# A change to a kernel

A Trainium2 kernel in Tile for eight cores. Each change is traced through the code before it is run; then its result is given, and at the end why.

## The inputs

From the reference program:

~~~python
kernel_name = 'mk_macaron_d1_jaxref_r2_fcdcc5'
_drawn_inputs = setup_float32
def setup_float32(seed: int=0):
    np.random.seed(seed)
    _w = jnp.asarray
    def _L0_attn_setup():
        import jax, jax.numpy as jnp
        import numpy as np
        import math
        B, T, D, H = (2, 1024, 512, 16)
        DH = D // H
        def _rope_tensor(t, dh):
            pos = jnp.arange(t, dtype=jnp.float32)
            angles = pos[:, None] / 10000.0 ** (jnp.arange(0, dh, 2, dtype=jnp.float32) / dh)
            rope = jnp.stack([jnp.cos(angles), jnp.sin(angles)], axis=-1).reshape(t, dh)
            return rope
        def _rotate(x):
            return jnp.stack([-x[..., 1::2], x[..., 0::2]], axis=-1).reshape(x.shape)
        key = jax.random.key(0)
        k1, k2, k3 = jax.random.split(key, 3)
        x = jax.random.normal(k1, (B, T, D), dtype=jnp.float32)
        Wqkv = jax.random.normal(k2, (3 * D, D), dtype=jnp.float32) * 0.02
        bqkv = jnp.zeros((3 * D,), dtype=jnp.float32)
        Wproj = jax.random.normal(k3, (D, D), dtype=jnp.float32) * 0.02
        bproj = jnp.zeros((D,), dtype=jnp.float32)
        return {'x': x, 'Wqkv': Wqkv, 'bqkv': bqkv, 'Wproj': Wproj, 'bproj': bproj}
    _L0_attn_in = _L0_attn_setup()
    def _L0_ffn_setup():
        import jax, jax.numpy as jnp
        import numpy as np
        D_MODEL = 512
        M = 64
        INNER = 16
        key = jax.random.key(0)
        ks = jax.random.split(key, 9)
        def init(k, shape, fan_in):
            bound = 1.0 / np.sqrt(fan_in)
            return jax.random.uniform(k, shape, jnp.float32, -bound, bound)
        x = jax.random.normal(ks[0], (16, 2048, D_MODEL), dtype=jnp.float32)
        Win = init(ks[1], (D_MODEL, M), D_MODEL)
        bin_ = init(ks[2], (M,), D_MODEL)
        W1 = init(ks[3], (M, INNER), 1)
        b1 = init(ks[4], (M, INNER), 1)
        W2 = init(ks[5], (M, INNER), INNER)
        b2 = init(ks[6], (M,), INNER)
        Wout = init(ks[7], (M, D_MODEL), M)
        bout = init(ks[8], (D_MODEL,), M)
        return {'x': x, 'Win': Win, 'bin_': bin_, 'W1': W1, 'b1': b1, 'W2': W2, 'b2': b2, 'Wout': Wout, 'bout': bout}
    _L0_ffn_in = _L0_ffn_setup()
    _d = {'L0_attn_x': _L0_attn_in['x'], 'L0_attn_Wqkv': _L0_attn_in['Wqkv'], 'L0_attn_bqkv': _L0_attn_in['bqkv'], 'L0_attn_Wproj': _L0_attn_in['Wproj'], 'L0_attn_bproj': _L0_attn_in['bproj'], 'L0_ffn_Win': _L0_ffn_in['Win'], 'L0_ffn_bin_': _L0_ffn_in['bin_'], 'L0_ffn_W1': _L0_ffn_in['W1'], 'L0_ffn_b1': _L0_ffn_in['b1'], 'L0_ffn_W2': _L0_ffn_in['W2'], 'L0_ffn_b2': _L0_ffn_in['b2'], 'L0_ffn_Wout': _L0_ffn_in['Wout'], 'L0_ffn_bout': _L0_ffn_in['bout']}
    _x0 = _d['L0_attn_x']
    _d['L0_attn_x'] = jax.random.normal(jax.random.fold_in(jax.random.key(0), 1), (4, 2048, 512), dtype=_x0.dtype)
    del _x0
    return _d
def setup_float32(seed=0):
    import zlib
    import numpy as np
    out = dict(_drawn_inputs(seed))
    spreads = {'L0_attn_bqkv': (0.0, 0.1), 'L0_attn_bproj': (0.0, 0.1)}
    factors = {'L0_ffn_bin_': 8.0}
    for name, (base, spread) in spreads.items():
        noise = np.random.default_rng([zlib.crc32(name.encode()), seed]).standard_normal(out[name].shape)
        drawn = base * np.exp(spread * noise) if base else spread * noise
        out[name] = jnp.asarray(drawn.astype(out[name].dtype))
    for name, factor in factors.items():
        out[name] = (out[name] * factor).astype(out[name].dtype)
    return out
def setup_inputs():
    return {k: jnp.asarray(v).astype(jnp.bfloat16) for k, v in setup_float32(0).items()}
~~~

## The kernel

This version passes the check below. Parts that the changes do not touch are left out, as marked.

~~~python
import ml_dtypes
import numpy as np
from concourse import mybir
from concourse.libnrt import (
    TRN2_NUM_CORES_PER_NODE,
    PhysicalAddress,
    get_dma_mask_from_physical,
    logical_to_physical_core_id,
)
F32 = mybir.dt.float32
BF16 = mybir.dt.bfloat16
ACT = mybir.ActivationFunctionType
OP = mybir.AluOpType
POOL = mybir.EngineType.Pool
D = 512
H = 16
DH = 32
NG = 4
NQ = 4
CW = 256
LT = 1024
VW = 33
S_BUFS = 3
W_BUFS = 1
LOW = 2.0 ** -60
LEAD = 5
def input_shard_spec():
    return {"L0_attn_x": (("core_a", "core_b"), None, None)}
def _tables():
# ... lines 30 to 34 left out
    for r in range(2):
# ... lines 36 to 38 left out
        rope[r, :, 0] = np.tile(tab, (4, 1))
        rope[r, :, 1] = np.tile(1.0 - tab, (4, 1))
        own = (i[:, None] <= i[None, :]).astype(np.float32)
        other = np.full((64, 64), float(r))
# ... lines 43 to 60 left out
def kernel(tc, ins, outs):
# ... lines 62 to 72 left out
    with ExitStack() as es:
        cp = es.enter_context(tc.sbuf_pool(name="cp", bufs=1))
        wp = es.enter_context(tc.sbuf_pool(name="wp", bufs=2))
# ... lines 76 to 78 left out
        krecv = [cp.tile([128, NG, CW], BF16, name=f"krecv{q}") for q in range(NQ)]
        vE = [cp.tile([128, 2, H * VW], BF16, name=f"vE{q}") for q in range(NQ)]
        vO = [cp.tile([128, 2, H * VW], BF16, name=f"vO{q}") for q in range(NQ)]
        recv = [
            nc.dram_tensor(f"recv{q}", [4, 512, D], BF16)[:, :, :] for q in range(NQ)
        ]
        shared = [t[:] for t in (*krecv, *vE, *vO)] + recv
        cc = es.enter_context(
            tc.collective(
                replica_groups=[list(range(8))], shared_outs=shared, sems=2 * NQ
            )
        )
        pid = nc.sync.partition_id()
        r = pid % 2
        const = cp.tile([128, 3, 128], BF16, name="const")
        ident, rotp, onesrow = const[:, 0, :], const[:, 1, :], const[:, 2, :]
        xv = x_in[0].rearrange("(n a w i) d -> w a i n d", n=2 * NQ, a=2, w=2, i=64)
        xall = cp.tile([128, NQ, 2, D], BF16, name="xall")
        xt = [xall[:, q] for q in range(NQ)]
        win = cp.tile([128, 4, 128], BF16, name="win")
        w1 = cp.tile([64, 16], BF16, name="w1")
        w2r = cp.tile([8, 128], BF16, name="w2r")
        brow = ep.tile([1, 1792], BF16, name="brow")
        exw = cp.tile([128, 8 * 128], BF16, name="exw")
        gw = cp.tile([128, 8, 128], BF16, name="gw")
        wout = cp.tile([128, D], BF16, name="wout")
        bprow = cp.tile([128, D], BF16, name="bprow")
        wq_sb = ep.tile([128, 12, D], BF16, name="wq_sb")
        wpr_sb = ep.tile([128, 4, D], BF16, name="wpr_sb")
        rope = cp.tile([128, 2, LT], BF16, name="rope")
        mask = cp.tile([128, 2, 64], BF16, name="mask")
        eps = cp.tile([128, 1], F32, name="eps")
        def load_x(lo, hi):
            for a in range(2):
                nc.sync.dma_start(
                    out=xall[64 * a : 64 * a + 64].rearrange("p q j d -> p (q j) d")[
                        :, 2 * lo : 2 * hi
                    ],
                    in_=xv[bass_ds(r, 1), a, :, 2 * lo : 2 * hi].rearrange(
                        "w i n d -> (w i) n d"
                    ),
                )
# ... lines 121 to 162 left out
        causal = cp.tile([128, 2, 512], BF16, name="causal")
# ... lines 164 to 179 left out
        early = [True]
        flip = [0]
        late = {}
        def bank(dt=F32):
            n = 512 if dt == F32 else 1024
            if not late:
                return ps_e.tile([128, n], dt, name="wk")[:]
            if early[0]:
                return late["s"].tile([128, 2 * n], dt, name="sc")[:, 0:n]
            return late["p"].tile([128, n], dt, name="wk")[:]
        def evac(dst, src):
            if early[0]:
                flip[0] += 1
            if early[0] and flip[0] % 2:
                nc.scalar.copy(dst, src)
            else:
                nc.vector.tensor_copy(dst, src)
        bias_f = cp.tile([128, 2], F32, name="bias_f")
        bias_s, bias_g = bias_f[:, 0:1], bias_f[:, 1:2]
        w2c = cp.tile([128, 8], BF16, name="w2c")
        bqk = cp.tile([128, 2, NG], F32, name="bqk")
        bv = cp.tile([128, H, DH], BF16, name="bv")
        wt = cp.tile([128, 3, 4, D], BF16, name="wt")
        wpt = cp.tile([128, 4, D], BF16, name="wpt")
        def small_weights():
# ... lines 205 to 211 left out
            w2p = ps_e.tile([128, 1024], BF16, name="wk")
# ... lines 213 to 268 left out
        def transpose_wproj():
            for kd in range(4):
                p = bank(BF16)
                for k in range(4):
                    nc.tensor.transpose(
                        p[:, 128 * k : 128 * k + 128],
                        wpr_sb[:, k, 128 * kd : 128 * kd + 128],
                        ident,
                    )
                evac(wpt[:, kd, :], p[:, 0:512])
                yield True
        def stats(src):
            st = wp.tile([128, 2, 6], F32, name="st")
            mv = wp.tile([128, 2, 2], F32, name="mv")
            rs = wp.tile([128, 2], F32, name="rs")
            def tile(j):
                nc.vector.bn_stats(st[:, j], src[:, j])
                nc.vector.bn_aggr(mv[:, j], st[:, j])
            return tile, mv, rs
        def layernorm_t(src, xT, sts=None):
            if sts is None:
                sts = stats(src)
                sts[0](0)
                sts[0](1)
            _, mv, rs = sts
            yield False
            nc.scalar.activation(rs[:], mv[:, :, 1], ACT.Ln, bias=eps[:])
            nc.scalar.activation(rs[:], rs[:], ACT.Exp, scale=-0.5)
            yield False
            xh = wp.tile([128, 2, D], BF16, name="xh")
            for j in range(2):
                if early[0] and j:
                    nb = wp.tile([128, 1], F32, name="nb")
                    nc.vector.scalar_tensor_tensor(
                        nb[:], mv[:, j, 0:1], -1.0, rs[:, j : j + 1],
                        op0=OP.mult, op1=OP.mult,
                    )
                    nc.scalar.activation(
                        xh[:, j], src[:, j], ACT.Identity, bias=nb[:],
                        scale=rs[:, j : j + 1],
                    )
                else:
                    nc.vector.tensor_scalar(
                        xh[:, j], src[:, j], mv[:, j, 0:1], rs[:, j : j + 1],
                        op0=OP.subtract, op1=OP.mult,
                    )
            yield False
            yield from transposed(xh, xT)
        def transposed(xh, xT):
            p = None
            for j in range(2):
                if early[0] or j == 0:
                    p = bank(BF16)
                o = 0 if early[0] else 512 * j
                for kd in range(4):
                    nc.tensor.transpose(
                        p[:, o + 128 * kd : o + 128 * kd + 128],
                        xh[:, j, 128 * kd : 128 * kd + 128],
                        ident,
                    )
                if early[0]:
                    evac(
                        xT[:, :, 128 * j : 128 * j + 128],
                        p[:, 0:512].rearrange("p (k c) -> p k c", k=4),
                    )
            if not early[0]:
                nc.vector.tensor_copy(
                    xT[:].rearrange("p k (j c) -> p j k c", j=2),
                    p.rearrange("p (j k c) -> p j k c", j=2, k=4),
                )
            yield True
        def ffn(xT, res, dst, sts=None):
            p = bank()
            for kd in range(4):
                nc.tensor.matmul(
                    p[:, 0:CW], lhsT=win[:, kd, :], rhs=xT[:, kd, :],
                    start=kd == 0, stop=kd == 3,
                )
            sT = wp.tile([128, CW], BF16, name="sT")
            add_bias(sT[:], p[:, 0:CW], bias_s)
            yield True
            hT = wp.tile([128, 8, CW], BF16, name="hT")
            for k in range(0, 8, 2):
                p = bank()
                for e in range(2):
                    nc.tensor.matmul(
                        p[:, CW * e : CW * e + CW],
                        lhsT=exw[:, 128 * (k + e) : 128 * (k + e) + 128],
                        rhs=sT[:], start=True, stop=True,
                    )
                dsth = hT[:, k : k + 2, :]
                srch = p[:, 0:512].rearrange("p (e c) -> p e c", e=2)
                if early[0] and k % 4:
                    nc.scalar.activation(dsth, srch, ACT.Relu)
                else:
                    nc.vector.tensor_scalar(dsth, srch, 0.0, None, op0=OP.max)
                yield True
            p = bank()
            for k in range(8):
                nc.tensor.matmul(
                    p[:, 0:CW], lhsT=gw[:, k, :], rhs=hT[:, k, :],
                    start=k == 0, stop=k == 7,
                )
            gT = wp.tile([128, CW], BF16, name="gT")
            add_bias(gT[:], p[:, 0:CW], bias_g)
            yield True
            for j in range(2):
                p = bank()
                fold = early[0] and j == 1 and res.dtype == BF16
                nc.tensor.matmul(
                    p[:, 0:D], lhsT=gT[:, 128 * j : 128 * j + 128], rhs=wout[:],
                    start=True, stop=not fold,
                )
                if fold:
                    nc.tensor.matmul(
                        p[:, 0:D], lhsT=ident, rhs=res[:, j], start=False, stop=True
                    )
                    nc.scalar.copy(dst[:, j], p[:, 0:D])
                else:
                    nc.vector.tensor_tensor(dst[:, j], p[:, 0:D], res[:, j], op=OP.add)
                if sts is not None:
                    sts[0](j)
                yield True
        def add_bias(dst, src, bias):
            if early[0]:
                nc.scalar.activation(dst, src, ACT.Identity, bias=bias)
            else:
                nc.vector.tensor_scalar(dst, src, bias, None, op0=OP.add)
        x1 = [cp.tile([128, 2, D], F32, name=f"x1_{q}") for q in range(NQ)]
        qT = [cp.tile([128, NG, CW], BF16, name=f"qT{q}") for q in range(NQ)]
        kT = [cp.tile([128, NG, CW], BF16, name=f"kT{q}") for q in range(NQ)]
        vown = [cp.tile([128, 2, H, VW], BF16, name=f"vown{q}") for q in range(NQ)]
        kall = [cp.tile([128, NG, 4, 128], BF16, name=f"kall{q}") for q in range(NQ)]
        for q in range(NQ):
            nc.vector.memset(vown[q][:, :, :, 32:33], 1.0)
        def qk(q, xT, c, dstT):
            xT = xT() if callable(xT) else xT
            cs = slice(CW * q, CW * q + CW)
            for g0 in range(0, NG, 2):
                raw = wp.tile([128, 2, CW], BF16, name="raw")
# ... lines 409 to 423 left out
                t1 = wp.tile([128, 2, CW], BF16, name="t1")
# ... lines 425 to 434 left out
                t2 = wp.tile([128, 2, CW], BF16, name="t2")
# ... lines 436 to 443 left out
                )
        def vproj(q, xT):
            xT = xT() if callable(xT) else xT
            for j in range(2):
# ... lines 448 to 459 left out
        NODE = TRN2_NUM_CORES_PER_NODE
# ... lines 461 to 483 left out
        def kcopy(q, own):
            for a in range(2):
                dst = kall[q][:].rearrange("p g (j a) s -> p g j a s", a=2)[:, :, :, a]
                src = kT[q] if own else krecv[q]
                src = src[:].rearrange("p g (j a i) -> p g j a i", j=2, a=2)[:, :, :, a]
                lo = 64 * (a if own else 1 - a)
                nc.vector.tensor_copy(dst[:, :, :, lo : lo + 64], src)
        def arrive(q):
            cc.wait_inc(
                cc.sems[q], 48, acquire=[krecv[q][:], vE[q][:], vO[q][:]]
            )
            kcopy(q, False)
        SC = DH ** -0.5
        pidx = [0]
        def units(q):
            res = []
            for i in range(2 * q):
                res.append([(2 * i, 0, 256, 0), (2 * i + 1, 0, 256, 256)])
            m = 4 * q
            res.append([(m + 1, 64, 192, 0), (m, 0, 256, 192)])
            res.append([(m + 3, 192, 64, 0), (m + 2, 128, 128, 64)])
            return res
        ysb = {}
        rden = {}
        def vblock(m, h):
            t = vE if m % 2 == 0 else vO
            return t[m // 4][:, (m % 4) // 2, VW * h : VW * h + VW]
        def scores(q, g, u, piece):
            width = sum(s[2] for s in u)
            pt = ptile[pidx[0] % NP]
            pidx[0] += 1
            tiles = [late["s"].tile([128, 2, 512], F32, name="sc") for _ in range(2)]
            for m, c0, w, off in u:
                for h in range(4):
                    nc.tensor.matmul(
                        tiles[h // 2][:, h % 2, off : off + w],
                        lhsT=kall[m // 4][32 * h : 32 * h + 32, g, m % 4, :],
                        rhs=qT[q][32 * h : 32 * h + 32, g, c0 : c0 + w],
                        start=True, stop=True,
                    )
            piece()
            for pr in range(2):
                nc.scalar.activation(
                    pt[:, 2 * pr : 2 * pr + 2, 64 : 64 + width],
                    tiles[pr][:, :, 0:width], ACT.Exp, scale=SC,
                )
            if u[0][0] >= 4 * q:
                b = u[1][3]
                dia = pt[:, :, 64 : 64 + 2 * b].rearrange("p h (b c) -> p h b c", b=2)
                dia = dia[:, :, :, 0:64]
                nc.gpsimd.tensor_tensor(
                    dia, dia, mask[:].unsqueeze(1).broadcast_to([128, 4, 2, 64]),
                    op=OP.mult,
                )
            return pt
        accs = {}
        def values(q, g, ui, us, pt):
            u = us[ui]
            if ui == 0:
                accs[0] = late["a"].tile([128, 2, 4, VW], F32, name="acc")
                accs[1] = set()
            acc, first = accs[0], accs[1]
            n_last = {}
            for vi, v in enumerate(us):
                for si, (m, c0, w, off) in enumerate(v):
                    for tt in range(2):
                        if c0 < 128 * tt + 128:
                            n_last[tt] = (vi, si)
            for si, (m, c0, w, off) in enumerate(u):
                for tt in range(2):
                    lo = 128 * tt - c0
                    if lo + 128 <= 0:
                        continue
                    for h in range(4):
                        if lo >= 0:
                            st = pt[:, h, 64 + off + lo : 64 + off + lo + 128]
                        else:
                            st = pt[:, h, 0:128]
                        nc.tensor.matmul(
                            acc[:, tt, h, :], lhsT=st, rhs=vblock(m, 4 * g + h),
                            start=tt not in first, stop=n_last[tt] == (ui, si),
                            skip_group_check=True,
                        )
                    first.add(tt)
            if ui == len(us) - 1:
                rd = rden[q][:, g]
                nc.vector.reciprocal(rd, acc[:, :, :, 32:33])
                nc.vector.tensor_tensor(
                    ysb[q][:].rearrange("p t (h d) -> p t h d", h=H)[
                        :, :, 4 * g : 4 * g + 4, :
                    ],
                    acc[:, :, :, 0:32], rd.broadcast_to([128, 2, 4, 32]), op=OP.mult,
                )
        flag = {}
        def check(qs):
            n = 32 * len(qs)
            rd = rden_all[:, qs[0] : qs[-1] + 1].rearrange("p q g t h o -> p (q g t h o)")
            good = wp.tile([128, 96], F32, name="good")
            cnt = wp.tile([128, 1], F32, name="cnt")
            cntb = wp.tile([128, 1], BF16, name="cntb")
            nc.vector.tensor_scalar(good[:, 0:n], rd, LOW, None, op0=OP.is_ge)
            nc.vector.scalar_tensor_tensor(
                good[:, 0:n], rd, 1.0 / LOW, good[:, 0:n], op0=OP.is_le, op1=OP.mult
            )
            nc.vector.tensor_reduce(
                cnt[:], good[:, 0:n], axis=mybir.AxisListType.X, op=OP.add
            )
            nc.vector.tensor_copy(cntb[:], cnt[:])
            yield False
            p = bank()
            nc.tensor.matmul(
                p[0:1, 0:1], lhsT=cntb[:], rhs=vown[0][:, 0, 0, 32:33],
                start=True, stop=True,
            )
            flag[qs] = wp.tile([1, 1], mybir.dt.int32, name="flag")
            nc.vector.tensor_scalar(
                flag[qs][:], p[0:1, 0:1], -1.0, 128.0 * n, op0=OP.mult, op1=OP.add
            )
            yield True
        def exact_attention(q):
            prob, probT = (
                t[:].rearrange("p h c -> p (h c)")[:, 0:2048] for t in ptile[0:2]
            )
            nk = q + 1
            sc = late["s"].tile([128, 2, 512], F32, name="sc")
            wk = late["p"].tile([128, 1024], BF16, name="wk")
            acc = wk[:].bitcast(F32)[:, 0:VW]
            mx = wp.tile([128, NQ], F32, name="mx")
            nm = wp.tile([128, 1], F32, name="nm")
            def score(g, h, tt, c):
                s = sc[:, c % 2]
                nc.tensor.matmul(
                    s, lhsT=qT[q][32 * h : 32 * h + 32, g, 128 * tt : 128 * tt + 128],
                    rhs=kall[c][32 * h : 32 * h + 32, g].rearrange("p m c -> p (m c)"),
                    start=True, stop=True,
                )
                if c == q:
                    nc.vector.tensor_tensor(s, s, causal[:, tt], op=OP.add)
                return s
            for g in range(NG):
                for h in range(4):
                    for tt in range(2):
                        for c in range(nk):
                            nc.vector.tensor_reduce(
                                mx[:, c : c + 1], score(g, h, tt, c),
                                axis=mybir.AxisListType.X, op=OP.max,
                            )
                        nc.vector.tensor_reduce(
                            nm[:], mx[:, 0:nk], axis=mybir.AxisListType.X, op=OP.max
                        )
                        nc.vector.tensor_scalar(nm[:], nm[:], -SC, None, op0=OP.mult)
                        for c in range(nk):
                            nc.scalar.activation(
                                prob[:, 512 * c : 512 * c + 512], score(g, h, tt, c),
                                ACT.Exp, scale=SC, bias=nm[:],
                            )
                            for m in range(4):
                                nc.tensor.transpose(
                                    wk[:, 128 * m : 128 * m + 128],
                                    prob[:, 512 * c + 128 * m : 512 * c + 128 * m + 128],
                                    ident,
                                )
                            nc.vector.tensor_copy(
                                probT[:, 512 * c : 512 * c + 512], wk[:, 0:512]
                            )
                        for m in range(4 * nk):
                            nc.tensor.matmul(
                                acc, lhsT=probT[:, 128 * m : 128 * m + 128],
                                rhs=vblock(m, 4 * g + h), start=m == 0, stop=m == 4 * nk - 1,
                            )
                        nc.vector.reciprocal(nm[:], acc[:, 32:33])
                        o0 = DH * (4 * g + h)
                        nc.vector.tensor_scalar(
                            ysb[q][:, tt, o0 : o0 + DH], acc[:, 0:32], nm[:], None,
                            op0=OP.mult,
                        )
            for t in ptile[0:2]:
                nc.vector.memset(t[:, :, 0:64], 0.0)
        def finish(q):
            yT = wp.tile([128, 4, CW], BF16, name="yT")
            yield from transposed(ysb[q], yT)
            x2 = wp.tile([128, 2, D], F32, name="x2")
            sts = stats(x2)
            for j in range(2):
                p = bank()
                for kd in range(4):
                    nc.tensor.matmul(
                        p[:, 0:D], lhsT=yT[:, kd, 128 * j : 128 * j + 128],
                        rhs=wpt[:, kd, :], start=kd == 0, stop=False,
                    )
                nc.tensor.matmul(
                    p[:, 0:D], lhsT=onesrow, rhs=bprow[:], start=False, stop=True
                )
                nc.vector.tensor_tensor(x2[:, j], p[:, 0:D], x1[q][:, j], op=OP.add)
                sts[0](j)
                yield True
            xT = wp.tile([128, 4, CW], BF16, name="xT")
            yield from layernorm_t(x2, xT, sts)
            yield from ffn(xT, x2, ysb[q])
        def ship(qs):
            bad = nc.values_load(
                flag[qs][0:1, 0:1], engines=(ENG.PE, ENG.Activation, ENG.DVE),
                min_val=0, max_val=12288,
            )
            with tc.If(bad > 0):
                for q in qs:
                    exact_attention(q)
                    drain(finish(q))
            for q in qs:
                gather(q, ysb[q])
        ov = out.rearrange("b (q j a w i) d -> b w q a i j d", q=NQ, j=2, a=2, w=2, i=64)
        def gather(q, o):
            sem = cc.sems[NQ + q]
            for arm in tc.SwitchCoreId([POOL], n=4 * NODE):
                me = int(arm) % NODE
                first = arm.logical - arm.logical % 8
                rank = arm.logical % 8
                peer = logical_to_physical_core_id(first, arm.node_id_4, trn_type="TRN2") % NODE
                if rank:
                    pa = PhysicalAddress.from_phys(peer)
                    dst = recv[q][rank // 2].rearrange(
                        "(j a w i) d -> w a i j d", j=2, a=2, w=2
                    )[rank % 2]
                    for a in range(2):
                        cc.remote_dma(
                            dst[a], o[64 * a : 64 * a + 64], remote_sem=sem, pid=pa.pnc,
                            routing_id=pa.rid, dma_engine_mask=masks8(me, peer),
                        )
                else:
                    cc.wait_inc(sem, 7 * 16, acquire=[recv[q]])
            with tc.If(pid == 0):
                part = recv[q][0].rearrange("(j a w i) d -> w a i j d", j=2, a=2, w=2)[1]
                for a in range(2):
                    pa_ = slice(64 * a, 64 * a + 64)
                    nc.sync.dma_start(out=ov[0, 0, q, a], in_=o[pa_])
                nc.sync.dma_start(
                    out=out[1:4, 512 * q : 512 * q + 512, :], in_=recv[q][1:4]
                )
                for a in range(2):
                    nc.sync.dma_start(out=ov[0, 1, q, a], in_=part[a])
        def masks8(a, b):
            m, n = get_dma_mask_from_physical(a, b), 0
            for e in range(16):
                if m >> e & 1:
                    n += 1
                    if n > 8:
                        m &= ~(1 << e)
            return m
        rden_all = cp.tile([128, NQ, NG, 2, 4, 1], F32, name="rden")
        for q in range(NQ):
            ysb[q] = cp.tile([128, 2, D], BF16, name=f"ysb{q}")
            rden[q] = rden_all[:, q]
        x1T = {}
        def x1T_(q):
            return lambda: x1T[q]
        def prework_a(q):
            xT = wp.tile([128, 4, CW], BF16, name="xT")
            yield from layernorm_t(xt[q], xT)
            sts = stats(x1[q])
            yield from ffn(xT, xt[q], x1[q], sts)
            x1T[q] = wp.tile([128, 4, CW], BF16, name="x1T")
            yield from layernorm_t(x1[q], x1T[q], sts)
        def prework_k(q):
            yield from qk(q, x1T[q], 1, kT[q])
            yield from vproj(q, x1T[q])
            kcopy(q, True)
            send(q)
        def prework_q(q):
            yield from qk(q, x1T[q], 0, qT[q])
            if q:
                arrive(q)
        def drain(gen):
            for _ in gen:
                pass
        def prework(q):
            yield from prework_a(q)
            yield from prework_k(q)
            yield from prework_q(q)
        def chain(*gens):
            for gen in gens:
                yield from gen
        def together(*gens):
            gens = list(gens)
            while gens:
                for gen in list(gens):
                    try:
                        next(gen)
                    except StopIteration:
                        gens.remove(gen)
        ENG = mybir.EngineType
# ... lines 774 to 778 left out
        c0 = chain(prework_a(0), qk(0, x1T_(0), 1, kT[0]), vproj(0, x1T_(0)))
# ... lines 780 to 794 left out
        early[0] = False
# ... lines 796 to 800 left out
        NP = 5
        ptile = [lp.tile([128, 4, 576], BF16, name=f"pt{k}") for k in range(NP)]
        for t in ptile:
            nc.gpsimd.memset(t[:, :, 0:64], 0.0)
        steps = []
        for q in range(NQ):
            us = units(q)
            for g in range(NG):
                for ui in range(len(us)):
                    steps.append((q, g, ui, us))
        pre = {q: prework(q) for q in range(2, NQ)}
        pre[1] = prework_q(1)
        queue = [pre[1], pre[2], pre[3]]
        def slot():
            for gen in list(queue):
                r = next(gen, None)
                if r is None:
                    queue.remove(gen)
                elif r:
                    return
        LAG = 2
        pts = []
        shipped = True
        arrive(0)
        for n, (q, g, ui, us) in enumerate(steps):
            if g == 0 and ui == 0:
                while q and pre[q] in queue:
                    slot()
            if not shipped and not queue:
                ship((0, 1, 2))
                shipped = True
            pts.append(scores(q, g, us[ui], slot))
            if n >= LAG:
                m = steps[n - LAG]
                values(*m, pts[n - LAG])
                if q < 2 and n % 2:
                    slot()
                if m[1] == NG - 1 and m[2] == len(m[3]) - 1:
                    if m[0] < NQ - 1:
                        queue.append(finish(m[0]))
                    if m[0] == NQ - 2:
                        queue.append(check((0, 1, 2)))
                        shipped = False
        for n in range(len(steps) - LAG, len(steps)):
            values(*steps[n], pts[n])
        early[0] = True
        while queue:
            slot()
        if not shipped:
            ship((0, 1, 2))
        drain(chain(check((3,)), finish(3)))
        ship((3,))
def bass_ds(start, size):
    import concourse.bass as bass
    return bass.ds(start, size)
~~~

## The check

Each version is built for the chip and then run in the instruction-level simulator with its race detector on. The run must end, and the outputs must be finite and agree with the reference within bounds. A version can fail by a data race, a semaphore race, a deadlock, NaN or inf, wrong values, a read of memory that it has not written, or a refusal by the build. The simulator fills memory that was never written with NaN and refuses most reads of bytes that still belong to an earlier tile. Tile gives a tile its slot at its first write; tiles of one tag take their slots in the order in which the code first writes them, while other ready work may be reordered; a deadlock over slots is found when the kernel is built. The race detector takes semaphore waits and drains, with what follows from them, as order. Queue order serves between TensorE's matmuls and transposes, except in the row-tile case below; on another engine it does not order a compute instruction's write after an earlier compute instruction's read, whatever the distance. It also counts as data races, when nothing orders them, two engines on one PSUM bank and 32-partition quadrant, reads included; two matmuls from different row tiles of one tiling mode into one bank and quadrant; and two Pool instructions in which different Q7 cores both read or both write the same 16 partitions, the cores being counted from each operand's start partition. A wait on an engine's compute instruction covers its earlier compute instructions. Most reads of SBUF or PSUM bytes last written under another tensor's name are refused, padding included.

## Change 1, to the kernel above

~~~diff
--- before.py
+++ after.py
@@ -85,7 +85,7 @@
         shared = [t[:] for t in (*krecv, *vE, *vO)] + recv
         cc = es.enter_context(
             tc.collective(
-                replica_groups=[list(range(8))], shared_outs=shared, sems=2 * NQ
+                replica_groups=[list(range(8))], shared_outs=shared, sems=2 * NQ + 1
             )
         )
         pid = nc.sync.partition_id()
@@ -285,7 +285,7 @@
                 nc.vector.bn_stats(st[:, j], src[:, j])
                 nc.vector.bn_aggr(mv[:, j], st[:, j])
             return tile, mv, rs
-        def layernorm_t(src, xT, sts=None):
+        def layernorm_t(src, xT, sts=None, js=(0, 1)):
             if sts is None:
                 sts = stats(src)
                 sts[0](0)
@@ -296,7 +296,7 @@
             nc.scalar.activation(rs[:], rs[:], ACT.Exp, scale=-0.5)
             yield False
             xh = wp.tile([128, 2, D], BF16, name="xh")
-            for j in range(2):
+            for j in js:
                 if early[0] and j:
                     nb = wp.tile([128, 1], F32, name="nb")
                     nc.vector.scalar_tensor_tensor(
@@ -313,13 +313,13 @@
                         op0=OP.subtract, op1=OP.mult,
                     )
             yield False
-            yield from transposed(xh, xT)
-        def transposed(xh, xT):
+            yield from transposed(xh, xT, js)
+        def transposed(xh, xT, js=(0, 1)):
             p = None
-            for j in range(2):
-                if early[0] or j == 0:
+            for j in js:
+                if early[0] or j == js[0]:
                     p = bank(BF16)
-                o = 0 if early[0] else 512 * j
+                o = 0 if early[0] else 512 * (j - js[0])
                 for kd in range(4):
                     nc.tensor.transpose(
                         p[:, o + 128 * kd : o + 128 * kd + 128],
@@ -332,33 +332,39 @@
                         p[:, 0:512].rearrange("p (k c) -> p k c", k=4),
                     )
             if not early[0]:
+                n = len(js)
                 nc.vector.tensor_copy(
-                    xT[:].rearrange("p k (j c) -> p j k c", j=2),
-                    p.rearrange("p (j k c) -> p j k c", j=2, k=4),
+                    xT[:, :, 128 * js[0] : 128 * js[0] + 128 * n].rearrange(
+                        "p k (j c) -> p j k c", j=n
+                    ),
+                    p[:, 0 : 512 * n].rearrange("p (j k c) -> p j k c", j=n, k=4),
                 )
             yield True
-        def ffn(xT, res, dst, sts=None):
+        def ffn(xT, res, dst, sts=None, js=(0, 1)):
+            w = 128 * len(js)
+            cs = slice(128 * js[0], 128 * js[0] + w)
             p = bank()
             for kd in range(4):
                 nc.tensor.matmul(
-                    p[:, 0:CW], lhsT=win[:, kd, :], rhs=xT[:, kd, :],
+                    p[:, 0:w], lhsT=win[:, kd, :], rhs=xT[:, kd, cs],
                     start=kd == 0, stop=kd == 3,
                 )
             sT = wp.tile([128, CW], BF16, name="sT")
-            add_bias(sT[:], p[:, 0:CW], bias_s)
+            add_bias(sT[:, cs], p[:, 0:w], bias_s)
             yield True
             hT = wp.tile([128, 8, CW], BF16, name="hT")
-            for k in range(0, 8, 2):
+            n = 512 // w
+            for k in range(0, 8, n):
                 p = bank()
-                for e in range(2):
+                for e in range(n):
                     nc.tensor.matmul(
-                        p[:, CW * e : CW * e + CW],
+                        p[:, w * e : w * e + w],
                         lhsT=exw[:, 128 * (k + e) : 128 * (k + e) + 128],
-                        rhs=sT[:], start=True, stop=True,
-                    )
-                dsth = hT[:, k : k + 2, :]
-                srch = p[:, 0:512].rearrange("p (e c) -> p e c", e=2)
-                if early[0] and k % 4:
+                        rhs=sT[:, cs], start=True, stop=True,
+                    )
+                dsth = hT[:, k : k + n, cs]
+                srch = p[:, 0:512].rearrange("p (e c) -> p e c", e=n)
+                if early[0] and (k // n) % 2:
                     nc.scalar.activation(dsth, srch, ACT.Relu)
                 else:
                     nc.vector.tensor_scalar(dsth, srch, 0.0, None, op0=OP.max)
@@ -366,13 +372,13 @@
             p = bank()
             for k in range(8):
                 nc.tensor.matmul(
-                    p[:, 0:CW], lhsT=gw[:, k, :], rhs=hT[:, k, :],
+                    p[:, 0:w], lhsT=gw[:, k, :], rhs=hT[:, k, cs],
                     start=k == 0, stop=k == 7,
                 )
             gT = wp.tile([128, CW], BF16, name="gT")
-            add_bias(gT[:], p[:, 0:CW], bias_g)
+            add_bias(gT[:, cs], p[:, 0:w], bias_g)
             yield True
-            for j in range(2):
+            for j in js:
                 p = bank()
                 fold = early[0] and j == 1 and res.dtype == BF16
                 nc.tensor.matmul(
@@ -495,14 +501,24 @@
             kcopy(q, False)
         SC = DH ** -0.5
         pidx = [0]
-        def units(q):
-            res = []
-            for i in range(2 * q):
-                res.append([(2 * i, 0, 256, 0), (2 * i + 1, 0, 256, 256)])
+        def units(q, js):
             m = 4 * q
-            res.append([(m + 1, 64, 192, 0), (m, 0, 256, 192)])
-            res.append([(m + 3, 192, 64, 0), (m + 2, 128, 128, 64)])
-            return res
+            if len(js) == 2:
+                res = [
+                    [(2 * i, 0, 256, 0), (2 * i + 1, 0, 256, 256)] for i in range(2 * q)
+                ]
+                res.append([(m + 1, 64, 192, 0), (m, 0, 256, 192)])
+                res.append([(m + 3, 192, 64, 0), (m + 2, 128, 128, 64)])
+                return res
+            c = 128 * js[0]
+            res = [
+                [(4 * i + k, c, 128, 128 * k) for k in range(4)] for i in range(q)
+            ]
+            m += 2 * js[0]
+            last = [(m + 1, c + 64, 64, 0), (m, c, 128, 64)]
+            if js[0]:
+                last += [(m - 2, c, 128, 192), (m - 1, c, 128, 320)]
+            return res + [last]
         ysb = {}
         rden = {}
         def vblock(m, h):
@@ -537,23 +553,25 @@
                 )
             return pt
         accs = {}
-        def values(q, g, ui, us, pt):
+        def values(q, js, g, ui, us, pt):
             u = us[ui]
             if ui == 0:
                 accs[0] = late["a"].tile([128, 2, 4, VW], F32, name="acc")
-                accs[1] = set()
-            acc, first = accs[0], accs[1]
+                accs[1] = True
+            acc = accs[0]
+            def holds(tt, c0, w):
+                return c0 < 128 * tt + 128 and c0 + w > 128 * tt
             n_last = {}
             for vi, v in enumerate(us):
                 for si, (m, c0, w, off) in enumerate(v):
-                    for tt in range(2):
-                        if c0 < 128 * tt + 128:
+                    for tt in js:
+                        if holds(tt, c0, w):
                             n_last[tt] = (vi, si)
             for si, (m, c0, w, off) in enumerate(u):
-                for tt in range(2):
+                for tt in js:
+                    if not holds(tt, c0, w):
+                        continue
                     lo = 128 * tt - c0
-                    if lo + 128 <= 0:
-                        continue
                     for h in range(4):
                         if lo >= 0:
                             st = pt[:, h, 64 + off + lo : 64 + off + lo + 128]
@@ -561,29 +579,38 @@
                             st = pt[:, h, 0:128]
                         nc.tensor.matmul(
                             acc[:, tt, h, :], lhsT=st, rhs=vblock(m, 4 * g + h),
-                            start=tt not in first, stop=n_last[tt] == (ui, si),
+                            start=accs[1], stop=n_last[tt] == (ui, si),
                             skip_group_check=True,
                         )
-                    first.add(tt)
+                        accs[1] = False
             if ui == len(us) - 1:
-                rd = rden[q][:, g]
-                nc.vector.reciprocal(rd, acc[:, :, :, 32:33])
+                ts = slice(js[0], js[-1] + 1)
+                rd = rden[q][:, g, ts]
+                nc.vector.reciprocal(rd, acc[:, ts, :, 32:33])
                 nc.vector.tensor_tensor(
                     ysb[q][:].rearrange("p t (h d) -> p t h d", h=H)[
-                        :, :, 4 * g : 4 * g + 4, :
+                        :, ts, 4 * g : 4 * g + 4, :
                     ],
-                    acc[:, :, :, 0:32], rd.broadcast_to([128, 2, 4, 32]), op=OP.mult,
+                    acc[:, ts, :, 0:32], rd.broadcast_to([128, len(js), 4, 32]),
+                    op=OP.mult,
                 )
         flag = {}
-        def check(qs):
-            n = 32 * len(qs)
-            rd = rden_all[:, qs[0] : qs[-1] + 1].rearrange("p q g t h o -> p (q g t h o)")
+        def check(qs, js=(0, 1)):
+            n = 16 * len(qs) * len(js)
+            rd = rden_all[:, qs[0] : qs[-1] + 1, :, js[0] : js[-1] + 1, :, 0]
+            if len(js) == 1:
+                rd = rd[:, 0, :, 0]
+            else:
+                rd = rd.rearrange("p q g t h -> p (q g t h)")
             good = wp.tile([128, 96], F32, name="good")
+            gd = good[:, 0:n]
+            if len(js) == 1:
+                gd = gd.rearrange("p (g h) -> p g h", g=NG)
             cnt = wp.tile([128, 1], F32, name="cnt")
             cntb = wp.tile([128, 1], BF16, name="cntb")
-            nc.vector.tensor_scalar(good[:, 0:n], rd, LOW, None, op0=OP.is_ge)
+            nc.vector.tensor_scalar(gd, rd, LOW, None, op0=OP.is_ge)
             nc.vector.scalar_tensor_tensor(
-                good[:, 0:n], rd, 1.0 / LOW, good[:, 0:n], op0=OP.is_le, op1=OP.mult
+                gd, rd, 1.0 / LOW, gd, op0=OP.is_le, op1=OP.mult
             )
             nc.vector.tensor_reduce(
                 cnt[:], good[:, 0:n], axis=mybir.AxisListType.X, op=OP.add
@@ -595,12 +622,12 @@
                 p[0:1, 0:1], lhsT=cntb[:], rhs=vown[0][:, 0, 0, 32:33],
                 start=True, stop=True,
             )
-            flag[qs] = wp.tile([1, 1], mybir.dt.int32, name="flag")
+            flag[qs, js] = wp.tile([1, 1], mybir.dt.int32, name="flag")
             nc.vector.tensor_scalar(
-                flag[qs][:], p[0:1, 0:1], -1.0, 128.0 * n, op0=OP.mult, op1=OP.add
+                flag[qs, js][:], p[0:1, 0:1], -1.0, 128.0 * n, op0=OP.mult, op1=OP.add
             )
             yield True
-        def exact_attention(q):
+        def exact_attention(q, js):
             prob, probT = (
                 t[:].rearrange("p h c -> p (h c)")[:, 0:2048] for t in ptile[0:2]
             )
@@ -622,7 +649,7 @@
                 return s
             for g in range(NG):
                 for h in range(4):
-                    for tt in range(2):
+                    for tt in js:
                         for c in range(nk):
                             nc.vector.tensor_reduce(
                                 mx[:, c : c + 1], score(g, h, tt, c),
@@ -659,12 +686,12 @@
                         )
             for t in ptile[0:2]:
                 nc.vector.memset(t[:, :, 0:64], 0.0)
-        def finish(q):
+        def finish(q, js=(0, 1), after_y=None):
             yT = wp.tile([128, 4, CW], BF16, name="yT")
-            yield from transposed(ysb[q], yT)
+            yield from transposed(ysb[q], yT, js)
             x2 = wp.tile([128, 2, D], F32, name="x2")
             sts = stats(x2)
-            for j in range(2):
+            for j in js:
                 p = bank()
                 for kd in range(4):
                     nc.tensor.matmul(
@@ -678,22 +705,26 @@
                 sts[0](j)
                 yield True
             xT = wp.tile([128, 4, CW], BF16, name="xT")
-            yield from layernorm_t(x2, xT, sts)
-            yield from ffn(xT, x2, ysb[q])
-        def ship(qs):
+            if after_y is not None:
+                yield from after_y
+            yield from layernorm_t(x2, xT, sts, js)
+            yield from ffn(xT, x2, ysb[q], None, js)
+        def ship(qs, js=(0, 1)):
             bad = nc.values_load(
-                flag[qs][0:1, 0:1], engines=(ENG.PE, ENG.Activation, ENG.DVE),
+                flag[qs, js][0:1, 0:1], engines=(ENG.PE, ENG.Activation, ENG.DVE),
                 min_val=0, max_val=12288,
             )
-            with tc.If(bad > 0):
+            with tc.If(bad > 0, preferred_fallthrough_block=False):
                 for q in qs:
-                    exact_attention(q)
-                    drain(finish(q))
+                    exact_attention(q, js)
+                    drain(finish(q, js))
             for q in qs:
-                gather(q, ysb[q])
+                gather(q, js)
         ov = out.rearrange("b (q j a w i) d -> b w q a i j d", q=NQ, j=2, a=2, w=2, i=64)
-        def gather(q, o):
-            sem = cc.sems[NQ + q]
+        def gather(q, js):
+            sem = cc.sems[NQ + q + (len(js) == 1 and js[0])]
+            o = ysb[q]
+            t = slice(js[0], js[-1] + 1)
             for arm in tc.SwitchCoreId([POOL], n=4 * NODE):
                 me = int(arm) % NODE
                 first = arm.logical - arm.logical % 8
@@ -706,21 +737,23 @@
                     )[rank % 2]
                     for a in range(2):
                         cc.remote_dma(
-                            dst[a], o[64 * a : 64 * a + 64], remote_sem=sem, pid=pa.pnc,
-                            routing_id=pa.rid, dma_engine_mask=masks8(me, peer),
+                            dst[a, :, t], o[64 * a : 64 * a + 64, t], remote_sem=sem,
+                            pid=pa.pnc, routing_id=pa.rid, dma_engine_mask=masks8(me, peer),
                         )
                 else:
-                    cc.wait_inc(sem, 7 * 16, acquire=[recv[q]])
+                    cc.wait_inc(sem, 7 * 16, acquire=[recv[q][:, 256 * t.start : 256 * t.stop]])
             with tc.If(pid == 0):
                 part = recv[q][0].rearrange("(j a w i) d -> w a i j d", j=2, a=2, w=2)[1]
                 for a in range(2):
-                    pa_ = slice(64 * a, 64 * a + 64)
-                    nc.sync.dma_start(out=ov[0, 0, q, a], in_=o[pa_])
+                    nc.sync.dma_start(
+                        out=ov[0, 0, q, a][:, t], in_=o[64 * a : 64 * a + 64, t]
+                    )
+                rows = slice(512 * q + 256 * t.start, 512 * q + 256 * t.stop)
                 nc.sync.dma_start(
-                    out=out[1:4, 512 * q : 512 * q + 512, :], in_=recv[q][1:4]
+                    out=out[1:4, rows, :], in_=recv[q][1:4, 256 * t.start : 256 * t.stop]
                 )
                 for a in range(2):
-                    nc.sync.dma_start(out=ov[0, 1, q, a], in_=part[a])
+                    nc.sync.dma_start(out=ov[0, 1, q, a][:, t], in_=part[a][:, t])
         def masks8(a, b):
             m, n = get_dma_mask_from_physical(a, b), 0
             for e in range(16):
@@ -803,11 +836,11 @@
         for t in ptile:
             nc.gpsimd.memset(t[:, :, 0:64], 0.0)
         steps = []
-        for q in range(NQ):
-            us = units(q)
+        for q, js in ((0, (0, 1)), (1, (0, 1)), (2, (0, 1)), (3, (0,)), (3, (1,))):
+            us = units(q, js)
             for g in range(NG):
                 for ui in range(len(us)):
-                    steps.append((q, g, ui, us))
+                    steps.append((q, js, g, ui, us))
         pre = {q: prework(q) for q in range(2, NQ)}
         pre[1] = prework_q(1)
         queue = [pre[1], pre[2], pre[3]]
@@ -820,36 +853,44 @@
                     return
         LAG = 2
         pts = []
-        shipped = True
+        cargo = []
+        jobs = []
         arrive(0)
-        for n, (q, g, ui, us) in enumerate(steps):
+        for n, (q, js, g, ui, us) in enumerate(steps):
             if g == 0 and ui == 0:
                 while q and pre[q] in queue:
                     slot()
-            if not shipped and not queue:
-                ship((0, 1, 2))
-                shipped = True
+            if not queue and cargo:
+                ship(*cargo.pop(0))
+            if not queue and not cargo and jobs:
+                queue.extend(jobs.pop(0))
+                cargo.append(((3,), (0,)))
             pts.append(scores(q, g, us[ui], slot))
             if n >= LAG:
                 m = steps[n - LAG]
                 values(*m, pts[n - LAG])
+                if m[2] == NG - 1 and m[3] == len(m[4]) - 1:
+                    if m[0] < 3:
+                        queue.append(finish(m[0]))
+                    else:
+                        jobs.append([finish(3, m[1]), check((3,), m[1])])
+                    if m[0] == 2:
+                        queue.append(check((0, 1, 2)))
+                        cargo.append(((0, 1, 2),))
                 if q < 2 and n % 2:
                     slot()
-                if m[1] == NG - 1 and m[2] == len(m[3]) - 1:
-                    if m[0] < NQ - 1:
-                        queue.append(finish(m[0]))
-                    if m[0] == NQ - 2:
-                        queue.append(check((0, 1, 2)))
-                        shipped = False
         for n in range(len(steps) - LAG, len(steps)):
             values(*steps[n], pts[n])
         early[0] = True
         while queue:
             slot()
-        if not shipped:
-            ship((0, 1, 2))
-        drain(chain(check((3,)), finish(3)))
-        ship((3,))
+        for what in cargo:
+            ship(*what)
+        for job in jobs:
+            drain(chain(*job))
+            ship((3,), (0,))
+        drain(finish(3, (1,), check((3,), (1,))))
+        ship((3,), (1,))
 def bass_ds(start, size):
     import concourse.bass as bass
     return bass.ds(start, size)
~~~

### Trace

1. Hunks, in order.
   - `sems=2 * NQ + 1`: 9 semaphores instead of 8.
   - `layernorm_t` and `transposed` take `js`, limiting the `xh`, transpose and `xT` columns.
   - `ffn` takes `js`; widths become `w`, `cs`, `n`, touching `sT`, `hT`, `gT` and the `wk` banks.
   - `units(q, js)`: q=3 is split into two halves with new score offsets.
   - `values`: one `start` per `acc` tile, a `holds` test, and half-width `rden` and `ysb` writes.
   - `check`, `exact_attention`, `finish`, `ship`, `gather` take `js`; `flag` is keyed by `(qs, js)`; `If` gets a keyword.
   - `steps`, `cargo`, `jobs` and the tail are rescheduled.

2. Semaphores. Does an index or count go wrong? `cc.sems[NQ + q + (len(js) == 1 and js[0])]` gives 4, 5, 6 for q=0..2. For q=3 it gives 7 with js=(0,) and 8 with js=(1,), and the list has 9. Each of 7 peers still issues two `remote_dma` calls on one semaphore with masks of at most 8 engines, and the wait stays `7 * 16`. The two halves of q=3 use different semaphores, so neither wait can be met by the other's increments. Closed by that index expression.

3. Gather slices. `recv[3]` rows are `(j a w i)`, 256 per j. With t=0:1 the acquire covers rows 0:256 and with t=1:2 rows 256:512. `dst[a, :, t]` is [64, 1, 512], as is `o[64 * a : 64 * a + 64, t]`. The output rows are 1536:1792 and 1792:2048. All bytes read are in the acquired range or in `ysb[3][:, t]`.

4. `units`, js=(0,), q=3: three units [(4i+k, 0, 128, 128k)], then [(13,64,64,0),(12,0,128,64)]. With js=(1,) the last is [(15,192,64,0),(14,128,128,64),(12,128,128,192),(13,128,128,320)]. Widths are 512, 192 and 448, and each fits a 512-column bank. Is the mask placed right? `b = u[1][3]` is 64 in both last units, so `dia` covers columns 64:128 and 128:192: window 1 of block 13 and window 0 of block 12, or window 3 of block 15 and window 2 of block 14. The first three units start at m=0, 4, 8, below 12, so no mask is applied. The geometry is right.

5. `values`, reads of `pt`. Block 13 has lo=-64 and reads `pt[:, h, 0:128]`: zeros, then its 64 columns. Block 12 reads 128:256, and the exp wrote 64:256. With js=(1,), block 13 reads 384:512 and the exp wrote 64:512. No unwritten column is read.

6. `start=accs[1]`: only the first matmul of each `acc` tile has it. The tile is 2*4*33*4 = 1056 bytes, inside one bank. The Trainium skill's PSUM page says a first matmul clears the bits of the whole bank on the written quadrants, and later matmuls on disjoint columns find clear bits and overwrite. That is the form used here. In q=0 the tt=1 matmuls of block 1 read columns the Pool mask does not touch, so could they be reordered ahead of the start? No printed line shows such an inversion, and at most one block of a few rows would be at stake. Left as a small doubt about values.

7. `check` for one half: `rden_all[:, 3:4, :, 0:1, :, 0]` is [128,1,4,1,4], reduced to [128,4,4], and `gd` matches it. n=16, so the expected sum is 2048. The reciprocals wrote exactly `rden[3][:, g, ts]`. Three `flag` tiles rotate through two slots, and the first is loaded in `ship((0, 1, 2))` before the third is written. Nothing is wrong here.

8. Scheduling. There are 8+16+24+16+16 = 80 steps. The last step of (3,(0,)) is 63, so its job is appended at n=65. The job then runs either through `queue`, with `cargo` shipping it, or in the tail through `for job in jobs`. The last step of (3,(1,)) is 79, handled in the tail loop, which appends nothing; the explicit `finish(3, (1,), ...)` follows. So on every path `finish(3, (0,))` and `finish(3, (1,))` both run.

9. `transposed` and `ffn` by halves. With js=(0,), late mode: o=0, and `p[:, 0:512]` goes to `xT[:, :, 0:128]`. In `ffn`, w=128 and n=4, so k=0 and 4 with four 128-column matmuls filling 512 columns. `hT[:, k:k+4, 0:128]` and `gT[:, 0:128]` are written before they are read. With js=(1,), early mode, `evac` fills `xT[:, :, 128:256]`, and cs is 128:256. These are consistent.

10. `layernorm_t` by halves: which of its lines did not take `js`? `finish` makes `sts = stats(x2)`, which creates new tiles `st`, `mv`, `rs`. Its loop is now `for j in js:` with `sts[0](j)`, and `tile(j)` writes only `mv[:, j]` through `bn_aggr`. For js=(0,), only `mv[:, 0]` is written. Then `yield from layernorm_t(x2, xT, sts, js)` reaches, since `sts` is given, the unaltered line `nc.scalar.activation(rs[:], mv[:, :, 1], ACT.Ln, bias=eps[:])`. The operand `mv[:, :, 1]` is [128, 2]: element 1 of both j=0 and j=1. Who writes `mv[:, 1, 1]` in this tile? `sts[0](1)` is called only under `if sts is None` or from a loop containing j=1; neither happens. `after_y` is None here, and `check` does not touch `mv`.

11. What do those bytes hold? `mv` is a `wp` tile with two slots, used by every earlier `stats` call: `prework_a` and `finish` for q=0..2. The slot therefore still holds an earlier `mv` tile's bytes at [:, 1, 1], and the simulator refuses such a read. The value would never be used, because `rs[:, 1:2]` is not read for js=(0,), but the read itself happens. With js=(1,) the mirror case arises: `mv[:, 0, 1]` is unwritten in the last `finish`.

12. Remaining places. The `If` body's `finish(q, js)` has the same read but runs only if `bad > 0`. The keyword `preferred_fallthrough_block` is not described, so nothing is rested on it. `exact_attention` by halves overwrites `ptile[0:2]` only in that same untaken branch.

13. Weighing. The read of `mv[:, :, 1]` with only one half written is certain on every schedule, since both q=3 halves pass through it. The reorder doubt of step 6 is only possible, and would show later. The forecast is that the run stops at the first single-half layer norm, on a read of bytes that still belong to an earlier `mv` tile.

Verdict before the run: it reads memory that it has not written, or goes out of bounds (chance of passing: 4 in 100).

### Result

The version read memory that it had not written, or went out of bounds.

~~~text
concourse.bass_interp.WorkerFailure: Worker process crashed during simulation: 1 (exit code 1), 2 (exit code 1), 3 (exit code 1), 4 (exit code 1), 5 (exit code 1), 6 (exit code 1), 7 (exit code 1), 8 (exit code 1)
Worker 1 raised RuntimeError: Attempt to read data for sbuf tensor mv_11511 (id: 247) accessed memory that's potentially conflicting with
- mv_4218 (line 282, id: 193)
(The other workers' errors are in this exception's `raised`, an
~~~

## Trying a fix

Steps 10 and 11 found this. The tensor read, `mv_11511`, is a `stats(x2)` tile of a single-half `finish`; `mv_4218`, made at line 282, is the earlier owner of its slot. The repair must limit both `rs` activations to the columns named by `js`, which serves either half; the message's end is cut.

~~~diff
--- before.py
+++ after.py
@@ -293,6 +293,7 @@
             _, mv, rs = sts
             yield False
-            nc.scalar.activation(rs[:], mv[:, :, 1], ACT.Ln, bias=eps[:])
-            nc.scalar.activation(rs[:], rs[:], ACT.Exp, scale=-0.5)
+            ts = slice(js[0], js[-1] + 1)
+            nc.scalar.activation(rs[:, ts], mv[:, ts, 1], ACT.Ln, bias=eps[:])
+            nc.scalar.activation(rs[:, ts], rs[:, ts], ACT.Exp, scale=-0.5)
             yield False
             xh = wp.tile([128, 2, D], BF16, name="xh")
~~~

Each half now reads only the `mv` column that `sts[0](j)` wrote, and the normalisation reads only the same `rs` column; full calls are unchanged. No tile, slot or semaphore is added. The remaining risk is a second fault in the single `start` per `acc` tile, if a matmul on other columns is scheduled ahead of it, or in the split gather, neither of which the failed run settled. Passing is more likely than not. Chance of passing: 77 in 100.

The patched version passed the check.

The run confirms that limiting both `rs` activations to `ts` removes the refused read; it was not run on a chip. This is a cure: it adds no order and gives up no part of the change. No other printed place needs the same mending. The pass also shows that neither the single `start` per `acc` tile nor the split gather fails this check.

## Why change 1 failed

The deciding rule comes from the check's own text: most reads of bytes that still belong to an earlier tile are refused, and this one is, although its value is not used. In the passing kernel the loop over `range(2)`, or the two calls under `if sts is None`, filled both halves.

On a chip (not run) the code shows no harm. Junk would pass through Ln and Exp into the other column of `rs`, and `for j in js:` consumes only the written half.

The trace in hindsight. Steps 10 and 11 decided it, with the right cause.

Step 11 is false in "`rs[:, 1:2]` is not read for js=(0,)": the unaltered `nc.scalar.activation(rs[:], rs[:], ACT.Exp, scale=-0.5)` reads it; only its result goes unused.

Step 6 is false in "at most one block of a few rows": a start issued late would clear the bits under block 1's tt=1 sums, 128 query rows for each of four heads. The patched version keeps the single start, so its pass settles the doubt for the simulator only.

The counts 80, 63, 65, 1056, 2048 and the widths 512, 192, 448 recompute correctly.

To carry over. When a helper gains a parameter that limits which half is filled, check every instruction in it that still takes the whole tile, even where the extra result is never used.
